# A change to a kernel

A Trainium2 kernel in raw Bass. Each change is traced through the code before it is run; then its result is given, and at the end why.

## The inputs

The reference program's inputs, by name, type and shape:

~~~text
x: float32 [4, 1024, 256]
ctx_1024: float32 [4, 77, 256]
g_xattn: float32 [1]
g_ffn: float32 [1]
L0_xattn_Wq: float32 [256, 256]
L0_xattn_Wk: float32 [256, 256]
L0_xattn_Wv: float32 [256, 256]
L0_xattn_Wo: float32 [256, 256]
L0_xattn_bq: float32 [256]
L0_xattn_bk: float32 [256]
L0_xattn_bv: float32 [256]
L0_xattn_bo: float32 [256]
L0_ffn_Wg: float32 [256, 8]
L0_ffn_W1: float32 [8, 256, 512]
L0_ffn_W2: float32 [8, 512, 256]
~~~

## The kernel

This version passes the check below. Parts that the changes do not touch are left out, as marked.

~~~python
from contextlib import ExitStack
import numpy as np
import concourse.bass as bass
# ... lines 4 to 9 stand in the diff
AX = mybir.AxisListType
P = 128
B, S, D = 4, 1024, 256
KEYS = 77
# ... lines 14 to 19 stand in the diff
HC = H // P
UNITS = 2 * NT
UH = HEADS // 2
UC = UH * KEYS
QH = UH // 2
QC = QH * KEYS
KC = -(-UC // P)
UPAD = KC * P
WIN = 3
VW = DH + 1
HEAD0 = [min(P * i // KEYS, UH - WIN) for i in range(KC)]
GT = 2
NG = NT // GT
# ... lines 33 to 38 stand in the diff
RL = 4
HW = 512
def constants():
    p = np.arange(P)[:, None]
    row = np.arange(P)[None, :]
    head = [(P * i + p) // KEYS for i in range(KC)]
    parts = {
        "ident": p == row,
# ... lines 47 to 57 stand in the diff
        at[name] = (cols, cols + a.shape[1])
        cols += a.shape[1]
    return np.concatenate([a.astype(np.float32) for a in parts.values()], 1), at
def build(nc, x, ctx_in, g_xattn, g_ffn, wq, wk, wv, wo, bq, bk, bv, bo, wg, w1, w2, consts, out):
    _, at = constants()
    x1_dram = nc.dram_tensor("x1_scratch", (N, D), F32).ap()
    xn2_dram = nc.dram_tensor("xn2_scratch", (N, D), F32).ap()
# ... lines 65 to 70 left out
    ctx = ExitStack()
    with ctx:
        def sem(name):
# ... lines 74 to 86 stand in the diff
        with ExitStack() as early:
            ctx_sb = place(early, "ctx_sb", [KEYS, B, D])
# ... lines 89 to 96 left out
        tile_w = place(ctx, "tile_w", [P, CHOICES, NT])
        gather_at = place(ctx, "gather_at", [P, NJ], I32)
        scatter_at = place(ctx, "scatter_at", [P, NJ], I32)
        expert_at = place(ctx, "expert_at", [1, NJ], I32)
        with ExitStack() as a:
# ... lines 102 to 115 left out
            xs = [place(a, f"xs{i}", [P, GT, D]) for i in range(XBUF)]
            xn = place(a, "xn", [P, GT, D])
            xnT = place(a, "xnT", [P, DC, GT * P])
# ... lines 119 to 122 left out
            qTlo = [place(a, f"qTlo{i}", [P, DC, GT * P], F32R) for i in range(2)]
            prob = [place(a, f"prob{i}", [P, UPAD]) for i in range(2)]
            probT = [place(a, f"probT{i}", [P, KC, P]) for i in range(2)]
# ... lines 126 to 132 stand in the diff
            st1 = place(a, "st1", [P, GT, 6])
            mv1 = place(a, "mv1", [P, GT, 2])
            ve1 = place(a, "ve1", [P, GT])
# ... lines 136 to 144 left out
            half = place(a, "half", [P, GT])
        w2lo = place(ctx, "w2lo", [P, E * HC * D], F32R)
        with ExitStack() as r:
# ... lines 148 to 175 stand in the diff
            xgThi = [place(m, f"xgThi{i}", [P, DC, P], F32R) for i in range(2)]
            xgTlo = [place(m, f"xgTlo{i}", [P, DC, P], F32R) for i in range(2)]
            hrelu = place(m, "hrelu", [P, H])
# ... lines 179 to 184 stand in the diff
        y_in = [w[:, i * YW:(i + 1) * YW].bitcast(F32).rearrange("p (t k d) -> p t k d", k=CHOICES, d=D)
                for w in (w1hi, w1lo) for i in range(E * EW // YW)]
        pair = [ctx.enter_context(nc.psum_tensor(f"pair{i}", [P, 2, HW], F32)) for i in range(4)]
        bank = [pair[i // 2][:, i % 2, :] for i in range(8)]
        t_bank = [bank[4], bank[5]]
        v_bank = bank[5][:, 2 * P:]
        shared_bank = [bank[6], bank[7]]
        d_const, d_ctx, d_wk, d_wv, d_wq, d_wo, d_bk, d_bq, d_bv, d_bo, d_gate = (
# ... lines 193 to 199 stand in the diff
        p_init, p_xb, p_wlo = (sem("p_" + n) for n in ("init", "xb", "wlo"))
        p_kblock, p_klo, p_wqo, v_bo, v_bvw, v_ctxT, t_bo, a_wq, a_wo = (
            sem(n) for n in ("p_kblock", "p_klo", "p_wqo", "v_bo", "v_bvw", "v_ctxT", "t_bo", "a_wq", "a_wo"))
        p_own, p_nr1, p_nr2, p_xnT, p_q = (sem("p_" + n) for n in ("own", "nr1", "nr2", "xnT", "q"))
        a_xn, a_xn2, a_xnTf, a_qf = (sem("a_" + n) for n in ("xn", "xn2", "xnTf", "qf"))
        v_bn1, v_bn2, v_max, v_recip, v_ones = (sem("v_" + n) for n in ("bn1", "bn2", "max", "recip", "ones"))
        t_ctx, t_k, t_v = (sem("t_" + n) for n in ("ctx", "k", "v"))
        t_xnT, t_q, t_score, t_probT, t_pv, t_attnT, t_wo, t_xn2T, t_logit = (
            sem("t_" + n) for n in ("xnT", "q", "score", "probT", "pv", "attnT", "wo", "xn2T", "logit"))
        a_tanh, a_ctxT, a_kT, a_khi = (sem("a_" + n) for n in ("tanh", "ctxT", "kT", "khi"))
        a_xnT, a_q, a_exp, a_probT, a_attnT, a_xn2T, a_whi = (
            sem("a_" + n) for n in ("xnT", "q", "exp", "probT", "attnT", "xn2T", "whi"))
        v_init, v_kblock, v_klo, v_vals, v_var1, v_sub, v_attn, v_attnT = (
# ... lines 213 to 219 stand in the diff
        d_ys = [sem(f"d_ys{i}") for i in range(2)]
        d_yin = [sem(f"d_yin{i}") for i in range(NT // CT)]
        d_out = sem("d_out")
# ... lines 223 to 229 stand in the diff
            return t if not odd and 0 <= t < NT else None
        def group_at(s, lead):
            g, off = divmod(s + lead, 2 * GT)
            return g if not off and 0 <= g < NG else None
        attnT_tile = lambda s: tile_at(s, 3)
        wo_tile = lambda s: tile_at(s, 4)
        norm2_stats = lambda s: tile_at(s, 5)
        norm2_apply = lambda s: tile_at(s, 6)
        xn2T_tile = lambda s: tile_at(s, 7)
        logit_tile = lambda s: tile_at(s, 8)
        norm1_stats = lambda s: group_at(s, 9)
# ... lines 241 to 249 stand in the diff
            for b in range(B):
# ... lines 251 to 253 left out
        def key_split(s):
            step = key_step(s)
            if step and step[0] == 0:
                return step
            step = key_step(s - 1)
            return step if step and step[0] else None
        def weight_piece(s):
            return s // 8 if s % 8 == 2 and 0 <= s // 8 < E else None
# ... lines 262 to 273 stand in the diff
        def key_block(b, c):
            return (kT[:, c, b * KEYS:(b + 1) * KEYS].unsqueeze(1).broadcast_to([P, UH, KEYS]),
                    C("kmask").unsqueeze(2).broadcast_to([P, UH, KEYS]))
        def ctx_copies(c):
            return (ctxT[:, c, :, :].rearrange("p b (r k) -> p b r k", k=KEYS),
                    bank[c][:, 0:B * KEYS].rearrange("p (b k) -> p b k", k=KEYS).unsqueeze(2).broadcast_to([P, B, 3, KEYS]))
# ... lines 280 to 286 stand in the diff
                    sp.wait_ge(d_x1[g % XBUF], 16 * GT * (g // XBUF))
                    sp.wait_ge(a_xn2, GT * (g - XBUF + 1))
                sp.dma_start(xs[g % XBUF][:, :, :], x_rows[:, GT * g:GT * g + GT, :]).then_inc(d_x[g % XBUF], 16)
# ... lines 290 to 303 left out
            for s in SLOTS:
# ... lines 305 to 308 left out
                if t is not None:
                    sp.wait_ge(v_x1, t + 1)
                    sp.dma_start(x1_rows[:, t, :], xs[t // GT % XBUF][:, t % GT, :]).then_inc(d_x1[t // GT % XBUF], 16)
# ... lines 312 to 333 stand in the diff
            for c in range(NT // CT):
                sp.dma_start(y_in[c], y_rows[:, c * CT:(c + 1) * CT, :, :]).then_inc(d_yin[c], 16)
# ... lines 336 to 340 left out
        def _(pool):
# ... lines 342 to 357 left out
            def link(ins):
                own[0] += 1
                ins.then_inc(p_own, 1)
                pool.wait_ge(p_own, own[0])
# ... lines 362 to 366 left out
            for s in SLOTS:
# ... lines 368 to 408 left out
                if k is not None:
                    pool.wait_ge(a_whi, k + 1)
# ... lines 411 to 425 stand in the diff
                pool.indirect_dma_start(xg[j % XG][:, :], None, xn2_dram[:, :],
                                        bass.IndirectOffsetOnAxis(ap=gather_at[:, j:j + 1], axis=0)).then_inc(d_xg[j % XG], 16)
            for j in range(XG - 1):
                gather(j)
            for j in range(NJ):
# ... lines 431 to 436 stand in the diff
        def _(act):
# ... lines 438 to 455 left out
            for s in SLOTS:
# ... lines 457 to 465 left out
                                   ACT.Copy).then_inc(a_probT, 1)
# ... lines 467 to 476 stand in the diff
                    act.wait_ge(t_xn2T, t + 1)
# ... lines 478 to 521 left out
                step = key_split(s)
# ... lines 523 to 531 left out
                k = weight_piece(s)
# ... lines 533 to 540 stand in the diff
            def store_y(j):
                act.wait_ge(t_y, j + 1)
                if j >= 2:
# ... lines 544 to 549 stand in the diff
                    act.wait_ge(t_hT, j + 1)
# ... lines 551 to 568 left out
        def _(pe):
# ... lines 570 to 585 left out
            for c in range(DC):
                for d in range(DC):
                    mm = pe.matmul(bank[2 + c][:, 0:B * KEYS], wk_sb[:, d, c * P:(c + 1) * P],
# ... lines 589 to 592 left out
            for d in range(DC):
                mm = pe.matmul(bank[6][:, 0:D], bv_wide[:, d, :], wo_sb[:, d, :], start=(d == 0), stop=(d == DC - 1))
# ... lines 595 to 597 left out
            shared_n = [0]
# ... lines 599 to 605 stand in the diff
                if u is not None:
# ... lines 607 to 617 left out
                    for j in range(2):
                        js = slice(j * QC, (j + 1) * QC)
                        mm = three_pass(pair[u % 2][:, j, 0:QC],
# ... lines 621 to 624 left out
                if t is not None:
                    take_shared()
# ... lines 627 to 633 stand in the diff
                    take_shared()
                    pe.wait_ge(a_xn2T, t + 1)
                    for c in range(DC):
# ... lines 637 to 642 stand in the diff
                    b = t // (NT // B)
# ... lines 644 to 646 left out
                    for i in range(KC):
                        mm = pe.matmul(v_bank[:, 0:UH * VW], probT[u % 2][:, i, :], vals[:, b, c, i, :],
# ... lines 649 to 651 left out
                if t is not None:
                    take_shared()
                    pe.wait_ge(v_attn, 2 * t + 2)
                    for c in range(DC):
                        mm = pe.transpose(shared_place["attnT", t][:, c * P:(c + 1) * P], attn[:, c * P:(c + 1) * P], ident)
# ... lines 657 to 686 left out
                if n is not None:
# ... lines 688 to 691 left out
                    for d in range(DC):
                        cols = wv_sb[:, d, :].rearrange("p (c h e) -> p c (h e)", c=2, e=DH)
                        mm = pe.matmul(dst, ctxT[:, d, b, at0:at0 + P], cols[:, :, HEAD0[i] * DH:(HEAD0[i] + WIN) * DH],
# ... lines 695 to 697 left out
                if u is not None:
# ... lines 699 to 701 left out
                    for i in range(KC):
                        tb = t_bank[i // 3]
                        if i == 3 and u:
                            pe.wait_ge(v_attn, u)
# ... lines 706 to 723 stand in the diff
            for j in range(-3, NJ + 1):
                if 0 <= j < NJ:
# ... lines 726 to 728 left out
                    for c in range(HC):
                        mm = pe.transpose(bank[2 + j % 2][:, c * P:(c + 1) * P], hsq[j % 2][:, c * P:(c + 1) * P], ident)
# ... lines 731 to 763 left out
        def _(dve):
            own = [0]
            def link(ins):
                own[0] += 1
                ins.then_inc(v_own, 1)
                dve.wait_ge(v_own, own[0])
# ... lines 770 to 781 left out
            dve.tensor_copy(bv_wide[:, :, :], bv_sb[:, :].unsqueeze(2).broadcast_to([P, DC, P])).then_inc(v_bvw, 1)
            dve.wait_ge(d_bo, 16)
            dve.wait_ge(t_bo, 1)
# ... lines 785 to 791 stand in the diff
                    dve.wait_ge(v_sub, u1)
# ... lines 793 to 798 stand in the diff
                    dve.bn_stats(st2[:, :], xs[t2 // GT % XBUF][:, t2 % GT, :]).then_inc(v_bn2, 1)
                if u1 is not None:
# ... lines 801 to 803 left out
                    dve.tensor_tensor(prob[u1 % 2][:, 0:UC].rearrange("p (j h k) -> p j h k", j=2, k=KEYS), scores,
                                      rowmax[:, :].rearrange("p (j h) -> p j h", j=2).unsqueeze(3)
                                      .broadcast_to([P, 2, QH, KEYS]), ALU.subtract).then_inc(v_sub, 1)
                if t2 is not None:
# ... lines 808 to 813 stand in the diff
                    dve.tensor_copy(logits[:, t, :], shared_place["logit", t][:, 0:E]).then_inc(v_logit, 1)
                u = unit(s - 1)
                if u is not None:
                    t, c = divmod(u, 2)
                    dve.wait_ge(t_pv, u + 1)
# ... lines 819 to 824 stand in the diff
                    dve.wait_ge(p_nr1, g)
# ... lines 826 to 829 left out
                if u is not None:
                    dve.wait_ge(v_recip, u + 1)
                    if c == 0 and t:
                        dve.wait_ge(t_attnT, t)
# ... lines 834 to 839 stand in the diff
                    dve.tensor_tensor(attnTlo[:, :, :], shared_place["attnT", t][:, 0:D].rearrange("p (c n) -> p c n", n=P),
                                      attnThi[:, :, :].bitcast(F32), ALU.subtract).then_inc(v_attnT, 1)
# ... lines 842 to 856 left out
                if t is not None:
                    x1 = xs[t // GT % XBUF][:, t % GT, :]
                    dve.wait_ge(t_wo, t + 1)
# ... lines 860 to 865 stand in the diff
                    dve.wait_ge(a_kT, c + 1)
                    dve.wait_ge(v_klo, c)
                    dve.tensor_tensor(kblock[:, :, :], *key_block(0, c), ALU.mult).then_inc(v_kblock, 1)
# ... lines 869 to 975 stand in the diff
                    dve.tensor_tensor(hTlo[j % 2][:, :, :].rearrange("p c n -> p (c n)"), bank[2 + j % 2][:, :],
                                      hThi[j % 2][:, :, :].rearrange("p c n -> p (c n)").bitcast(F32),
                                      ALU.subtract).then_inc(v_hT, 1)
# ... lines 979 to 984 left out
                if 0 <= j + 2 < NJ:
                    i = j + 2
                    dve.wait_ge(a_relu, i + 1)
# ... lines 988 to 994 stand in the diff
                    for i in range(CT):
                        t = c * CT + i
                        ins = dve.scalar_tensor_tensor(out=x1_all[:, t, :], in0=y_in[c][:, i, k, :],
# ... lines 998 to 1022 left out
~~~

## The check

Each version is built for the chip and then run in the instruction-level simulator with its race detector on. The run must end, and the outputs must be finite and agree with the reference within bounds. A version can fail by a data race, a semaphore race, a deadlock, NaN or inf, wrong values, a read of memory that it has not written, or a refusal by the build. The simulator fills memory that was never written with NaN and refuses most reads of bytes that still belong to an earlier tile.

## Change 1, to the kernel above

~~~diff
--- before.py
+++ after.py
@@ -4,6 +4,7 @@
 from concourse import mybir
 F32 = mybir.dt.float32
 F32R = mybir.dt.float32r
+BF16 = mybir.dt.bfloat16
 I32 = mybir.dt.int32
 ALU = mybir.AluOpType
 ACT = mybir.ActivationFunctionType
@@ -14,6 +15,7 @@
 HEADS, DH = 16, 16
 E, H = 8, 512
 EPS = 1e-5
+LOW = -3e38
 N = B * S
 NT = N // P
 DC = D // P
@@ -33,6 +35,7 @@
 GPB = NG // B
 CHOICES = 2
 NJ = (CHOICES * N + E * (P - 1)) // P
+NJE = NJ + NJ % 2
 NC = NT * CHOICES
 XBUF = 5
 XG = 9
@@ -47,11 +50,12 @@
         "before": p < row,
         "kmask": p // DH == np.arange(UH)[None, :],
         "vmask": np.concatenate([head[i] == HEAD0[i] + np.arange(WIN)[None, :] for i in range(KC)], 1),
+        "lowest": E - np.arange(E)[None, :] + 0 * p,
         "iota": row + 0 * p,
-        "token": P * np.arange(NT)[None, :] + p,
-        "spare": CHOICES * N + P * np.arange(NJ)[None, :] + p,
-        "lowest": E - np.arange(E)[None, :] + 0 * p,
-        "full": P * np.arange(NT)[None, :] + 0 * p,
+        "token": P * np.arange(NT)[None, :] + p + 1,
+        "spare": CHOICES * N + P * np.arange(NJ)[None, :] + p + CHOICES,
+        "upto": np.concatenate([np.arange(E)[None, :] <= e for e in range(E)]
+                               + [np.arange(E)[None, :] < e for e in range(E)], 1) + 0 * p,
     }
     at, cols = {}, 0
     for name, a in parts.items():
@@ -74,13 +78,23 @@
             return ctx.enter_context(nc.semaphore(name))
         def place(stack, name, shape, dt=F32):
             return stack.enter_context(nc.sbuf_tensor(name, shape, dt))
-        cst = place(ctx, "cst", [P, consts.shape[1]])
+        cst = place(ctx, "cst", [P, at["iota"][0]])
         C = lambda name: cst[:, at[name][0]:at[name][1]]
         ident = C("ident")
         ones = place(ctx, "ones", [P, P])
         logits = place(ctx, "logits", [P, NT, E])
         gates = place(ctx, "gates", [P, 2])
         tg = place(ctx, "tg", [P, 2])
+        pick = place(ctx, "pick", [P, CHOICES, NT, E], BF16)
+        best = place(ctx, "best", [P, CHOICES, NT])
+        rank = place(ctx, "rank", [P, CHOICES, NT])
+        chosen = place(ctx, "chosen", [P, GT, E])
+        masked = place(ctx, "masked", [P, GT, E])
+        key = place(ctx, "key", [P, GT])
+        both = place(ctx, "both", [P, GT, E])
+        place_te = place(ctx, "place_te", [P, GT, E])
+        placed = place(ctx, "placed", [P, CHOICES, GT, E])
+        count = place(ctx, "count", [P, E])
         w1hi = place(ctx, "w1hi", [P, E * DC * H], F32R)
         w1lo = place(ctx, "w1lo", [P, E * DC * H], F32R)
         EW = DC * H
@@ -126,7 +140,7 @@
             attn = place(a, "attn", [P, D])
             attnThi = place(a, "attnThi", [P, DC, P], F32R)
             attnTlo = place(a, "attnTlo", [P, DC, P], F32R)
-            xn2 = [place(a, f"xn2{i}", [P, D]) for i in range(2)]
+            xn2 = place(a, "xn2", [P, D])
             xn2T = place(a, "xn2T", [P, DC, P])
             rowmax = place(a, "rowmax", [P, UH])
             recip = place(a, "recip", [P, UH])
@@ -148,28 +162,27 @@
             raw2 = [place(r, f"raw2{i}", [P, EW]) for i in range(2)]
             PART = NT // 2
             onehot_row = [place(r, f"onehot_row{i}", [P, PART, P], F32R) for i in range(2)]
-            onehot_tile = [place(r, f"onehot_tile{i}", [P, PART, 2 * NJ], F32R) for i in range(2)]
+            onehot_tile = [place(r, f"onehot_tile{i}", [P, PART, NJE], F32R) for i in range(2)]
+            hit = [place(r, f"hit{i}", [P, PART, NJE]) for i in range(2)]
+            cst2 = place(r, "cst2", [P, consts.shape[1] - at["iota"][0]])
+            C2 = lambda name: cst2[:, at[name][0] - at["iota"][0]:at[name][1] - at["iota"][0]]
             ended = place(r, "ended", [1, NJ, E - 1])
-            TE = [P, NT, E]
-            lgm = place(r, "lgm", TE)
-            prob8 = place(r, "prob8", TE)
-            pick = [place(r, f"pick{i}", TE) for i in range(CHOICES)]
-            count = [place(r, f"count{i}", TE) for i in range(2)]
-            slot_te = place(r, "slot_te", TE)
-            totals = lgm
-            top = place(r, "top", [P, CHOICES, NT])
-            small = place(r, "small", [P, 4, NT])
-            slot = place(r, "slot", [P, CHOICES, NT])
-            slot_i = place(r, "slot_i", [P, NC], I32)
-            srow_i = place(r, "srow_i", [P, NC], I32)
-            stile_i = place(r, "stile_i", [P, NC], I32)
-            srow = place(r, "srow", [P, NC])
-            stile = place(r, "stile", [P, NC])
+            ended_n = place(r, "ended_n", [1, NJ])
+            picked = place(r, "picked", [P, CHOICES * NT, E])
+            rank_i = place(r, "rank_i", [P, NC], I32)
+            row_i = place(r, "row_i", [P, NC], I32)
+            tile_i = place(r, "tile_i", [P, NC], I32)
+            first_of = place(r, "first_of", [P, NC])
+            tile_of = place(r, "tile_of", [P, NC])
+            need_i = [place(r, f"need_i{i}", [P, E], I32) for i in range(2)]
             need = place(r, "need", [P, E])
-            first = [place(r, f"first{i}", [P, E]) for i in range(2)]
-            base = place(r, "base", [P, E])
-            listed = place(r, "listed", [P, 2 * NJ])
-            listf = place(r, "listf", [P, 3, NJ])
+            sums = place(r, "sums", [P, 2 * E, E])
+            bounds = place(r, "bounds", [P, 2 * E])
+            code0 = place(r, "code0", [P, NJ])
+            code = place(r, "code", [P, NJ])
+            second = place(r, "second", [P, NJ])
+            yrow = place(r, "yrow", [P, NJ])
+            empty = place(r, "empty", [P, NJ])
         with ExitStack() as m:
             x1_all = place(m, "x1_all", [P, NT, D])
             xg = [place(m, f"xg{i}", [P, D]) for i in range(XG)]
@@ -179,6 +192,9 @@
             hsq = [place(m, f"hsq{i}", [P, H]) for i in range(2)]
             hThi = [place(m, f"hThi{i}", [P, HC, P], F32R) for i in range(2)]
             hTlo = [place(m, f"hTlo{i}", [P, HC, P], F32R) for i in range(2)]
+            weight8 = place(m, "weight8", [P, NT, E])
+            weighed = place(m, "weighed", [P, CHOICES, NT, E])
+            total = place(m, "total", [P, NT])
             y_sb = [place(m, f"y_sb{i}", [P, D]) for i in range(2)]
             CT = 4
         YW = CT * CHOICES * D
@@ -193,7 +209,7 @@
             sem("d_" + n) for n in ("const", "ctx", "wk", "wv", "wq", "wo", "bk", "bq", "bv", "bo", "gate"))
         d_x = [sem(f"d_x{i}") for i in range(XBUF)]
         d_x1 = [sem(f"d_x1{i}") for i in range(XBUF)]
-        d_xn2 = [sem(f"d_xn2{i}") for i in range(2)]
+        d_xn2 = sem("d_xn2")
         d_raw = [sem(f"d_raw{i}") for i in range(2)]
         d_raw2 = [sem(f"d_raw2{i}") for i in range(2)]
         p_w2lo, a_w2hi = sem("p_w2lo"), sem("a_w2hi")
@@ -213,7 +229,9 @@
             sem("v_" + n) for n in ("init", "kblock", "klo", "vals", "var1", "sub", "attn", "attnT"))
         v_x1, v_var2, v_logit, v_own = (sem("v_" + n) for n in ("x1", "var2", "logit", "own"))
         a_own, a_prob8 = sem("a_own"), sem("a_prob8")
-        v_lgm, v_pick, v_row, v_tile, v_lists = (sem("v_" + n) for n in ("lgm", "pick", "row", "tile", "lists"))
+        v_tile, v_gather, v_lists, v_route, v_places = (
+            sem("v_" + n) for n in ("tile", "gather", "lists", "route", "places"))
+        d_cst2 = sem("d_cst2")
         t_rank, t_list = sem("t_rank"), sem("t_list")
         d_x1all = sem("d_x1all")
         d_xg = [sem(f"d_xg{i}") for i in range(XG)]
@@ -223,7 +241,7 @@
         t_xgT, t_h, t_hT, t_y = (sem("t_" + n) for n in ("xgT", "h", "hT", "y"))
         a_xgT, a_relu, a_hT, a_y = (sem("a_" + n) for n in ("xgT", "relu", "hT", "y"))
         v_xgT, v_hsq, v_hT, v_out = (sem("v_" + n) for n in ("xgT", "hsq", "hT", "out"))
-        SLOTS = range(-9, UNITS + 7)
+        SLOTS = range(-9, UNITS + 14)
         UB = UNITS // B
         def tile_at(s, lag):
             t, odd = divmod(s - lag, 2)
@@ -241,9 +259,10 @@
         norm1_apply = lambda s: group_at(s, 8)
         xnT_group = lambda s: group_at(s, 7)
         q_group = lambda s: group_at(s, 5)
+        count_group = lambda s: group_at(s, -14)
         def value_step(s):
             for b in range(B):
-                at_slots = [-9, -6, -5, -2, -1] if b == 0 else [UB * b - k for k in (10, 7, 6, 3, 2)]
+                at_slots = [-9, -6, -5, -2, -1] if b == 0 else [UB * b - k for k in (15, 11, 7, 4, 3)]
                 if s in at_slots:
                     return b * KC + at_slots.index(s)
         def key_step(s):
@@ -262,12 +281,27 @@
         def unit(u):
             return u if 0 <= u < UNITS else None
         def shared_steps(s):
-            steps = (("xn2T", xn2T_tile(s)), ("logit", logit_tile(s)), ("attnT", attnT_tile(s)), ("wo", wo_tile(s)),
-                     ("xnT", xnT_group(s)), ("q", q_group(s)), ("value", value_step(s)))
+            steps = (("xn2T", xn2T_tile(s)), ("logit", logit_tile(s)), ("count", count_group(s)),
+                     ("attnT", attnT_tile(s)), ("wo", wo_tile(s)), ("xnT", xnT_group(s)), ("q", q_group(s)), ("value", value_step(s)))
             return [step for step in steps if step[1] is not None]
         shared_order = [step for s in SLOTS for step in shared_steps(s)]
         shared_place = {step: shared_bank[n % 2] for n, step in enumerate(shared_order)}
         drained_by = {"xnT": a_xnTf, "q": a_qf, "attnT": v_attnT, "wo": v_x1, "xn2T": a_xn2T, "logit": v_logit, "value": v_vals}
+        first_steps = ["best0", "equal0", "lowest0", "key0", "pick0"]
+        second_steps = ["masked", "best1", "equal1", "lowest1", "key1", "pick1", "both"]
+        place_steps = [f"{what}{i}" for i in range(GT) for what in ("place", "count")]
+        rank_steps = ["placed", "rank"]
+        def route_plan(s):
+            plan = []
+            for lag, names in ((11, first_steps), (12, second_steps[:4]), (13, second_steps[4:]),
+                               (14, [None, None] + place_steps), (17, rank_steps)):
+                g = group_at(s, -lag)
+                if g is not None:
+                    plan += [name and (name, g) for name in names]
+            return plan
+        route_order = [step for s in SLOTS for step in route_plan(s) if step]
+        routed_at = {step: n + 2 for n, step in enumerate(route_order)}
+        ROUTED = 1 + len(route_order)
         x1_stores = [GT * len(range(i, NG, XBUF)) for i in range(XBUF)]
         def part_of(w, e):
             return w[:, e * EW:(e + 1) * EW]
@@ -280,7 +314,7 @@
         block = ctx.enter_context(nc.Block())
         @block.sync
         def _(sp):
-            sp.dma_start(cst[:, :], consts).then_inc(d_const, 16)
+            sp.dma_start(cst[:, :], consts[:, 0:at["iota"][0]]).then_inc(d_const, 16)
             sp.dma_start(wk_sb[:, :, :], wk.rearrange("(c p) n -> p c n", p=P)).then_inc(d_wk, 16)
             def load_x(g):
                 if g >= XBUF:
@@ -312,22 +346,22 @@
                 t = norm2_apply(s)
                 if t is not None:
                     sp.wait_ge(a_xn2, t + 1)
-                    sp.dma_start(xn2_dram[t * P:(t + 1) * P, :], xn2[t % 2][:, :]).then_inc(d_xn2[t % 2], 16)
+                    sp.dma_start(xn2_dram[t * P:(t + 1) * P, :], xn2[:, :]).then_inc(d_xn2, 16)
                     if t % GT == GT - 1 and t // GT + XBUF < NG:
                         load_x(t // GT + XBUF)
             sp.wait_ge(v_logit, NT)
             sp.wait_ge(p_wlo, E)
-            for i in range(2):
-                sp.wait_ge(d_xn2[i], 16 * (NT // 2))
+            sp.wait_ge(d_xn2, 16 * NT)
             for i in range(XBUF):
                 sp.wait_ge(d_x1[i], 16 * x1_stores[i])
+            sp.dma_start(cst2[:, :], consts[:, at["iota"][0]:]).then_inc(d_cst2, 16)
             for k in range(E):
                 if k >= 2:
                     sp.wait_ge(p_w2lo, k - 1)
                 sp.dma_start(raw2[k % 2][:, :].rearrange("p (c n) -> p c n", c=HC),
                              w2[k].rearrange("(c p) n -> p c n", p=P)).then_inc(d_raw2[k % 2], 16)
             sp.wait_ge(p_w2lo, E)
-            sp.wait_ge(v_lists, 1)
+            sp.wait_ge(v_places, 1)
             sp.dma_start(x1_all[:, :, :], x1_rows).then_inc(d_x1all, 16)
             for i in range(2):
                 sp.wait_ge(d_ys[i], 16 * len(range(i, NJ, 2)))
@@ -411,15 +445,14 @@
                     pool.tensor_tensor(part_of(w1lo, k), raw[k % 2][:, :], part_of(w1hi, k).bitcast(F32),
                                        ALU.subtract).then_inc(p_wlo, 1)
             pool.wait_ge(v_logit, NT)
-            for i in range(2):
-                pool.wait_ge(d_xn2[i], 16 * (NT // 2))
+            pool.wait_ge(d_xn2, 16 * NT)
             for i in range(XBUF):
                 pool.wait_ge(d_x1[i], 16 * x1_stores[i])
             for k in range(E):
                 pool.wait_ge(a_w2hi, k + 1)
                 pool.tensor_tensor(part_of(w2lo, k), raw2[k % 2][:, :], part_of(w2hi, k).bitcast(F32),
                                    ALU.subtract).then_inc(p_w2lo, 1)
-            pool.wait_ge(v_lists, 1)
+            pool.wait_ge(v_gather, 1)
             def gather(j):
                 if j >= XG:
                     pool.wait_ge(t_xgT, j - XG + 1)
@@ -431,6 +464,7 @@
                 if j + XG - 1 < NJ:
                     gather(j + XG - 1)
                 pool.wait_ge(a_y, j + 1)
+                pool.wait_ge(v_lists, 1)
                 pool.indirect_dma_start(y_dram[:, :], bass.IndirectOffsetOnAxis(ap=scatter_at[:, j:j + 1], axis=0),
                                         y_sb[j % 2][:, :], None).then_inc(d_ys[j % 2], 16)
         @block.scalar
@@ -467,10 +501,9 @@
                 t = norm2_apply(s)
                 if t is not None:
                     act.wait_ge(p_nr2, t + 1)
-                    if t >= 2:
-                        act.wait_ge(d_xn2[t % 2], 16 * (t // 2))
-                        act.wait_ge(t_xn2T, t - 1)
-                    act.activation(xn2[t % 2][:, :], xs[t // GT % XBUF][:, t % GT, :], ACT.Identity,
+                    act.wait_ge(d_xn2, 16 * t)
+                    act.wait_ge(t_xn2T, t)
+                    act.activation(xn2[:, :], xs[t // GT % XBUF][:, t % GT, :], ACT.Identity,
                                    bias=nr2[:, 0:1], scale=rs2[:, 0:1]).then_inc(a_xn2, 1)
                 t = xn2T_tile(s)
                 if t is not None:
@@ -533,8 +566,6 @@
                 if k is not None:
                     act.wait_ge(d_raw[k % 2], 16 * (k // 2 + 1))
                     act.activation(part_of(w1hi, k), raw[k % 2][:, :], ACT.Copy).then_inc(a_whi, 1)
-            act.wait_ge(v_lgm, 1)
-            act.activation(prob8[:, :, :], lgm[:, :, :], ACT.Exp).then_inc(a_prob8, 1)
             for k in range(E):
                 act.wait_ge(d_raw2[k % 2], 16 * (k // 2 + 1))
                 act.activation(part_of(w2hi, k), raw2[k % 2][:, :], ACT.Copy).then_inc(a_w2hi, 1)
@@ -544,6 +575,9 @@
                     act.wait_ge(d_ys[j % 2], 16 * (j // 2))
                 act.activation(y_sb[j % 2][:, :], bank[6 + j % 2][:, 0:D], ACT.Copy).then_inc(a_y, 1)
             for j in range(-3, NJ + 1):
+                if j == 3:
+                    act.wait_ge(v_route, ROUTED + 1)
+                    act.activation(weight8[:, :, :], weight8[:, :, :], ACT.Exp).then_inc(a_prob8, 1)
                 if 0 <= j - 2:
                     store_y(j - 2)
                 if 0 <= j < NJ:
@@ -599,7 +633,10 @@
             def take_shared():
                 if shared_n[0] >= 2:
                     what, n = shared_order[shared_n[0] - 2]
-                    pe.wait_ge(drained_by[what], n + 1)
+                    if what == "count":
+                        pe.wait_ge(v_route, routed_at[f"count{GT - 1}", n])
+                    else:
+                        pe.wait_ge(drained_by[what], n + 1)
                 shared_n[0] += 1
             for s in SLOTS:
                 u = unit(s + 2)
@@ -627,7 +664,7 @@
                     pe.wait_ge(a_xn2, t + 1)
                     for c in range(DC):
                         mm = pe.transpose(shared_place["xn2T", t][:, c * P:(c + 1) * P],
-                                          xn2[t % 2][:, c * P:(c + 1) * P], ident)
+                                          xn2[:, c * P:(c + 1) * P], ident)
                     mm.then_inc(t_xn2T, 1)
                 t = logit_tile(s)
                 if t is not None:
@@ -637,6 +674,15 @@
                         mm = pe.matmul(shared_place["logit", t][:, 0:E], xn2T[:, c, :], wg_sb[:, c, :],
                                        start=(c == 0), stop=(c == DC - 1))
                     mm.then_inc(t_logit, 1)
+                g = count_group(s)
+                if g is not None:
+                    take_shared()
+                    pe.wait_ge(v_route, routed_at["both", g])
+                    pickf = both[:, :, :].rearrange("p t e -> p (t e)")
+                    for i, rows_of in enumerate((C("before"), ones[:, :])):
+                        mm = pe.matmul(shared_place["count", g][:, i * GT * E:(i + 1) * GT * E], rows_of, pickf,
+                                       start=True, stop=True)
+                    mm.then_inc(t_rank, 1)
                 u = unit(s - 1)
                 if u is not None:
                     t, c = divmod(u, 2)
@@ -706,18 +752,14 @@
                         mm = pe.transpose(tb[:, (i % 3) * P:(i % 3 + 1) * P], prob[u % 2][:, i * P:(i + 1) * P], ident)
                         if i in (2, KC - 1):
                             mm.then_inc(t_probT, 1)
-            pe.wait_ge(v_pick, 1)
-            pickf = slot_te[:, :, :].rearrange("p t e -> p (t e)")
-            pe.matmul(bank[0][:, 0:NT * E], C("before"), pickf, start=True, stop=True)
-            pe.matmul(bank[1][:, 0:NT * E], ones[:, :], pickf, start=True, stop=True).then_inc(t_rank, 1)
             for q in range(NC // PART):
                 pe.wait_ge(v_tile, q + 1)
                 for i in range(PART):
                     n = q * PART + i
-                    mm = pe.matmul(bank[2 + n // NT][:, 0:2 * NJ], onehot_row[q % 2][:, i, :], onehot_tile[q % 2][:, i, :],
+                    mm = pe.matmul(bank[2 + n // NT][:, 0:NJE], onehot_row[q % 2][:, i, :], onehot_tile[q % 2][:, i, :],
                                    start=(n % NT == 0), stop=(n % NT == NT - 1))
                 mm.then_inc(t_list, 1)
-            pe.wait_ge(v_lists, 1)
+            pe.wait_ge(v_places, 1)
             pe.wait_ge(p_wlo, E)
             pe.wait_ge(p_w2lo, E)
             expert = [None] * NJ
@@ -785,7 +827,48 @@
             dve.wait_ge(a_tanh, 1)
             link(dve.tensor_tensor(bo_sb[:, :], bank[6][:, 0:D], bo_sb[:, :], ALU.add))
             dve.tensor_scalar(bo_sb[:, :], bo_sb[:, :], tg[:, 0:1], None, ALU.mult).then_inc(v_bo, 1)
+            def route_step(name, g):
+                ts = slice(g * GT, (g + 1) * GT)
+                kind, i = (name[:-1], int(name[-1])) if name[-1].isdigit() else (name, 0)
+                over_e = lambda a: a.unsqueeze(2).broadcast_to([P, GT, E])
+                values = masked[:, :, :] if i else logits[:, ts, :]
+                if kind == "best":
+                    return dve.tensor_reduce(best[:, i, ts], values, AX.X, ALU.max)
+                if kind == "equal":
+                    return dve.tensor_tensor(chosen[:, :, :], values, over_e(best[:, i, ts]), ALU.is_equal)
+                if kind == "lowest":
+                    return dve.tensor_tensor(chosen[:, :, :], chosen[:, :, :],
+                                             C("lowest").unsqueeze(1).broadcast_to([P, GT, E]), ALU.mult)
+                if kind == "key":
+                    return dve.tensor_reduce(key[:, :], chosen[:, :, :], AX.X, ALU.max)
+                if kind == "pick":
+                    return dve.tensor_tensor(pick[:, i, ts, :], chosen[:, :, :], over_e(key[:, :]), ALU.is_equal)
+                if kind == "masked":
+                    return dve.scalar_tensor_tensor(out=masked[:, :, :], in0=pick[:, 0, ts, :], scalar=LOW,
+                                                    in1=logits[:, ts, :], op0=ALU.mult, op1=ALU.add)
+                if kind == "both":
+                    dve.wait_ge(t_rank, g)
+                    return dve.tensor_tensor(both[:, :, :], pick[:, 0, ts, :], pick[:, 1, ts, :], ALU.add)
+                counts = shared_place["count", g][:, 0:2 * GT * E].rearrange("p (i t e) -> p i t e", i=2, e=E)
+                if kind == "place":
+                    dve.wait_ge(t_rank, g + 1)
+                    return dve.tensor_tensor(place_te[:, i, :], counts[:, 0, i, :], count[:, :], ALU.add)
+                if kind == "count":
+                    return dve.tensor_tensor(count[:, :], counts[:, 1, i, :], count[:, :], ALU.add)
+                if kind == "placed":
+                    return dve.tensor_tensor(placed[:, :, :, :], pick[:, :, ts, :], place_te[:, :, :].unsqueeze(1)
+                                             .broadcast_to([P, CHOICES, GT, E]), ALU.mult)
+                if kind == "rank":
+                    return dve.tensor_reduce(rank[:, :, ts], placed[:, :, :, :], AX.X, ALU.add)
+            dve.memset(count[:, :], 0.0).then_inc(v_route, 1)
             for s in SLOTS:
+                plan = route_plan(s)
+                def route_one():
+                    if plan and plan[0]:
+                        dve.wait_ge(v_route, routed_at[plan[0]] - 1)
+                        route_step(*plan[0]).then_inc(v_route, 1)
+                    if plan:
+                        plan.pop(0)
                 u1 = unit(s + 1)
                 if u1 is not None:
                     dve.wait_ge(t_score, u1 + 1)
@@ -793,6 +876,7 @@
                     scores = pair[u1 % 2][:, :, 0:QC].rearrange("p j (h k) -> p j h k", k=KEYS)
                     dve.tensor_reduce(rowmax[:, :].rearrange("p (j h) -> p j h", j=2), scores, AX.X,
                                       ALU.max).then_inc(v_max, 1)
+                route_one()
                 t2 = norm2_stats(s)
                 if t2 is not None:
                     dve.wait_ge(v_x1, t2 + 1)
@@ -808,6 +892,7 @@
                     dve.wait_ge(v_bn2, t2 + 1)
                     dve.wait_ge(p_nr2, t2)
                     dve.bn_aggr(mv2[:, :], st2[:, :]).then_inc(v_var2, 1)
+                route_one()
                 t = logit_tile(s)
                 if t is not None:
                     dve.wait_ge(t_logit, t + 1)
@@ -819,6 +904,7 @@
                     dve.wait_ge(v_attn, u)
                     pv = v_bank[:, 0:UH * VW].rearrange("p (h e) -> p h e", e=VW)
                     dve.reciprocal(recip[:, :], pv[:, :, DH]).then_inc(v_recip, 1)
+                route_one()
                 g = norm1_stats(s)
                 if g is not None:
                     dve.wait_ge(d_x[g % XBUF], 16 * (g // XBUF + 1))
@@ -834,6 +920,7 @@
                     dve.tensor_tensor(attn[:, c * P:(c + 1) * P].rearrange("p (h e) -> p h e", e=DH),
                                       pv[:, :, 0:DH], recip[:, :].unsqueeze(2).broadcast_to([P, UH, DH]),
                                       ALU.mult).then_inc(v_attn, 1)
+                route_one()
                 t = attnT_tile(s)
                 if t is not None:
                     dve.wait_ge(a_attnT, t + 1)
@@ -860,6 +947,7 @@
                     dve.wait_ge(p_xb, t // GT + 1)
                     dve.scalar_tensor_tensor(out=x1, in0=shared_place["wo", t][:, 0:D], scalar=tg[:, 0:1], in1=x1,
                                              op0=ALU.mult, op1=ALU.add).then_inc(v_x1, 1)
+                route_one()
                 step = key_step(s)
                 if step and step[0] == 0:
                     c = step[1]
@@ -869,107 +957,77 @@
                     dve.wait_ge(a_khi, c + 1)
                     dve.tensor_tensor(klo[0][:, c, :], kblock[:, :, :].rearrange("p h k -> p (h k)"),
                                       khi[0][:, c, :].bitcast(F32), ALU.subtract).then_inc(v_klo, 1)
-            TE = [P, NT, E]
-            over_e = lambda a: a.unsqueeze(2).broadcast_to(TE)
-            over_t = lambda a: a.unsqueeze(1).broadcast_to(TE)
+                while plan:
+                    route_one()
             tt = lambda *a: link(dve.tensor_tensor(*a))
             ts = lambda *a: link(dve.tensor_scalar(*a))
+            dve.wait_ge(v_route, ROUTED)
             dve.wait_ge(v_logit, NT)
             dve.wait_ge(p_wlo, E)
-            for i in range(2):
-                dve.wait_ge(d_xn2[i], 16 * (NT // 2))
+            dve.wait_ge(d_xn2, 16 * NT)
             for i in range(XBUF):
                 dve.wait_ge(d_x1[i], 16 * x1_stores[i])
-            best, second, key, tmp = top[:, 0, :], top[:, 1, :], small[:, 0, :], small[:, 1, :]
-            def choose(values, best_of, chosen):
-                link(dve.tensor_reduce(best_of, values, AX.X, ALU.max))
-                tt(chosen, values, over_e(best_of), ALU.is_equal)
-                tt(chosen, chosen, over_t(C("lowest")), ALU.mult)
-                link(dve.tensor_reduce(key, chosen, AX.X, ALU.max))
-                tt(chosen, chosen, over_e(key), ALU.is_equal)
-            choose(logits[:, :, :], best, pick[0][:, :, :])
-            dve.tensor_tensor(lgm[:, :, :], logits[:, :, :], over_e(best), ALU.subtract).then_inc(v_lgm, 1)
-            dve.wait_ge(v_lgm, 1)
-            link(dve.tensor_reduce(tmp, lgm[:, :, :], AX.X, ALU.min))
-            ts(tmp, tmp, 2.0, -1.0, ALU.mult, ALU.add)
-            tt(count[0][:, :, :], pick[0][:, :, :], over_e(tmp), ALU.mult)
-            tt(count[0][:, :, :], count[0][:, :, :], lgm[:, :, :], ALU.add)
-            choose(count[0][:, :, :], second, pick[1][:, :, :])
-            dve.tensor_tensor(slot_te[:, :, :], pick[0][:, :, :], pick[1][:, :, :], ALU.add).then_inc(v_pick, 1)
-            dve.wait_ge(a_prob8, 1)
-            link(dve.tensor_reduce(small[:, 2, :], prob8[:, :, :], AX.X, ALU.add))
-            link(dve.reciprocal(small[:, 2, :], small[:, 2, :]))
-            tt(prob8[:, :, :], prob8[:, :, :], over_e(small[:, 2, :]), ALU.mult)
-            for k in range(CHOICES):
-                tt(count[1][:, :, :], prob8[:, :, :], pick[k][:, :, :], ALU.mult)
-                link(dve.tensor_reduce(tile_w[:, k, :], count[1][:, :, :], AX.X, ALU.add))
-            tt(small[:, 3, :], tile_w[:, 0, :], tile_w[:, 1, :], ALU.add)
-            ts(small[:, 3, :], small[:, 3, :], 1e-8, None, ALU.add)
-            link(dve.reciprocal(small[:, 3, :], small[:, 3, :]))
-            tt(tile_w[:, :, :], tile_w[:, :, :], small[:, 3, :].unsqueeze(1).broadcast_to([P, CHOICES, NT]), ALU.mult)
-            ts(tile_w[:, :, :], tile_w[:, :, :], tg[:, 1:2], None, ALU.mult)
-            dve.wait_ge(t_rank, 1)
-            of_tile = totals[:, :, :]
-            link(dve.tensor_copy(of_tile.rearrange("p t e -> p (t e)"), bank[1][:, 0:NT * E]))
-            link(dve.tensor_copy(count[0][:, :, :], of_tile))
-            src, dst = count
-            step = 1
-            while step < NT:
-                link(dve.tensor_copy(dst[:, 0:step, :], src[:, 0:step, :]))
-                tt(dst[:, step:, :], src[:, step:, :], src[:, :NT - step, :], ALU.add)
-                src, dst = dst, src
-                step *= 2
-            tt(dst[:, :, :], over_t(src[:, NT - 1, :]), over_e(C("full")), ALU.is_gt)
-            link(dve.tensor_reduce(need[:, :], dst[:, :, :].rearrange("p t e -> p e t"), AX.X, ALU.add))
-            link(dve.tensor_copy(first[0][:, :], need[:, :]))
-            f, f2 = first
-            step = 1
-            while step < E:
-                link(dve.tensor_copy(f2[:, 0:step], f[:, 0:step]))
-                tt(f2[:, step:], f[:, step:], f[:, :E - step], ALU.add)
-                f, f2 = f2, f
-                step *= 2
-            tt(ended[:, :, :], f[0:1, 0:E - 1].unsqueeze(1).broadcast_to([1, NJ, E - 1]),
-               C("iota")[0:1, 0:NJ].unsqueeze(2).broadcast_to([1, NJ, E - 1]), ALU.is_le)
-            link(dve.tensor_reduce(listf[0:1, 0, :], ended[:, :, :], AX.X, ALU.add))
-            ts(expert_at[:, :], listf[0:1, 0, :], float(EW), None, ALU.mult)
-            tt(f2[:, :], f[:, :], need[:, :], ALU.subtract)
-            ts(base[:, :], f2[:, :], float(P), None, ALU.mult)
-            tt(src[:, :, :], src[:, :, :], of_tile, ALU.subtract)
-            tt(src[:, :, :], src[:, :, :], over_t(base[:, :]), ALU.add)
-            tt(src[:, :, :], src[:, :, :], bank[0][:, 0:NT * E].rearrange("p (t e) -> p t e", e=E), ALU.add)
-            for k in range(CHOICES):
-                tt(dst[:, :, :], src[:, :, :], pick[k][:, :, :], ALU.mult)
-                link(dve.tensor_reduce(slot[:, k, :], dst[:, :, :], AX.X, ALU.add))
-            link(dve.tensor_copy(slot_i[:, :], slot[:, :, :].rearrange("p k t -> p (k t)")))
-            ts(srow_i[:, :], slot_i[:, :], P - 1, None, ALU.bitwise_and)
-            ts(stile_i[:, :], slot_i[:, :], P.bit_length() - 1, None, ALU.logical_shift_right)
-            link(dve.tensor_copy(srow[:, :], srow_i[:, :]))
-            link(dve.tensor_copy(stile[:, :], stile_i[:, :]))
+            dve.wait_ge(d_cst2, 16)
+            ts(need_i[0][:, :], count[:, :], float(P - 1), None, ALU.add)
+            ts(need_i[1][:, :], need_i[0][:, :], P.bit_length() - 1, None, ALU.logical_shift_right)
+            link(dve.tensor_copy(need[:, :], need_i[1][:, :]))
+            tt(sums[:, :, :], C2("upto").rearrange("p (n e) -> p n e", e=E),
+               need[:, :].unsqueeze(1).broadcast_to([P, 2 * E, E]), ALU.mult)
+            link(dve.tensor_reduce(bounds[:, :], sums[:, :, :], AX.X, ALU.add))
+            dve.tensor_copy(rank_i[:, :], rank[:, :, :].rearrange("p k t -> p (k t)"))
+            tt(picked[:, :, :], pick[:, :, :, :].rearrange("p k t e -> p (k t) e"),
+               bounds[:, E:2 * E].unsqueeze(1).broadcast_to([P, NC, E]), ALU.mult)
+            dve.tensor_scalar(row_i[:, :], rank_i[:, :], P - 1, None, ALU.bitwise_and)
+            dve.tensor_scalar(tile_i[:, :], rank_i[:, :], P.bit_length() - 1, None, ALU.logical_shift_right)
+            link(dve.tensor_reduce(first_of[:, :], picked[:, :, :], AX.X, ALU.add))
+            tt(tile_of[:, :], first_of[:, :], tile_i[:, :], ALU.add)
             for q in range(NC // PART):
                 ns = slice(q * PART, (q + 1) * PART)
                 if q >= 2:
                     dve.wait_ge(t_list, q - 1)
-                dve.tensor_tensor(onehot_row[q % 2][:, :, :], srow[:, ns].unsqueeze(2).broadcast_to([P, PART, P]),
-                                  C("iota").unsqueeze(1).broadcast_to([P, PART, P]), ALU.is_equal)
-                hit = onehot_tile[q % 2][:, :, NJ:2 * NJ]
-                tt(hit, stile[:, ns].unsqueeze(2).broadcast_to([P, PART, NJ]),
-                   C("iota")[:, 0:NJ].unsqueeze(1).broadcast_to([P, PART, NJ]), ALU.is_equal)
+                hit_ins = dve.tensor_tensor(hit[q % 2][:, :, :], tile_of[:, ns].unsqueeze(2).broadcast_to([P, PART, NJE]),
+                                            C2("iota")[:, 0:NJE].unsqueeze(1).broadcast_to([P, PART, NJE]), ALU.is_equal)
+                own[0] += 1
+                hit_ins.then_inc(v_own, 1)
+                dve.tensor_tensor(onehot_row[q % 2][:, :, :], row_i[:, ns].unsqueeze(2).broadcast_to([P, PART, P]),
+                                  C2("iota").unsqueeze(1).broadcast_to([P, PART, P]), ALU.is_equal)
                 t0 = q * PART % NT
-                dve.tensor_tensor(onehot_tile[q % 2][:, :, 0:NJ], hit.bitcast(F32),
-                                  C("token")[:, t0:t0 + PART].unsqueeze(2).broadcast_to([P, PART, NJ]),
+                dve.wait_ge(v_own, own[0])
+                dve.tensor_tensor(onehot_tile[q % 2][:, :, :], hit[q % 2][:, :, :],
+                                  C2("token")[:, t0:t0 + PART].unsqueeze(2).broadcast_to([P, PART, NJE]),
                                   ALU.mult).then_inc(v_tile, 1)
             dve.wait_ge(t_list, NC // PART)
-            link(dve.tensor_copy(listed[:, :], bank[2][:, 0:2 * NJ]))
-            tok, filled, row = listf[:, 0, :], listf[:, 1, :], listf[:, 2, :]
-            tt(tok, listed[:, 0:NJ], bank[3][:, 0:NJ], ALU.add)
-            tt(filled, listed[:, NJ:2 * NJ], bank[3][:, NJ:2 * NJ], ALU.add)
-            link(dve.scalar_tensor_tensor(out=row, in0=tok, scalar=2.0, in1=bank[3][:, NJ:2 * NJ], op0=ALU.mult, op1=ALU.add))
-            ts(filled, filled, -1.0, 1.0, ALU.mult, ALU.add)
-            tt(filled, filled, C("spare"), ALU.mult)
-            tt(row, row, filled, ALU.add)
-            link(dve.tensor_copy(gather_at[:, :], tok))
-            dve.tensor_copy(scatter_at[:, :], row).then_inc(v_lists, 1)
+            dve.tensor_scalar(second[:, :], bank[3][:, 0:NJ], 0.0, None, ALU.is_gt)
+            link(dve.tensor_copy(code0[:, :], bank[2][:, 0:NJ]))
+            tt(code[:, :], code0[:, :], bank[3][:, 0:NJ], ALU.add)
+            dve.tensor_scalar(gather_at[:, :], code[:, :], -1.0, 0.0, ALU.add, ALU.max).then_inc(v_gather, 1)
+            dve.tensor_scalar(empty[:, :], code[:, :], 0.0, None, ALU.is_equal)
+            link(dve.scalar_tensor_tensor(out=yrow[:, :], in0=code[:, :], scalar=float(CHOICES), in1=second[:, :],
+                                          op0=ALU.mult, op1=ALU.add))
+            tt(empty[:, :], empty[:, :], C2("spare"), ALU.mult)
+            dve.scalar_tensor_tensor(out=scatter_at[:, :], in0=yrow[:, :], scalar=-float(CHOICES), in1=empty[:, :],
+                                     op0=ALU.add, op1=ALU.add).then_inc(v_lists, 1)
+            tt(ended[:, :, :], bounds[0:1, 0:E - 1].unsqueeze(1).broadcast_to([1, NJ, E - 1]),
+               C2("iota")[0:1, 0:NJ].unsqueeze(2).broadcast_to([1, NJ, E - 1]), ALU.is_le)
+            link(dve.tensor_reduce(ended_n[:, :], ended[:, :, :], AX.X, ALU.add))
+            dve.tensor_scalar(expert_at[:, :], ended_n[:, :], float(EW), None, ALU.mult).then_inc(v_places, 1)
+            over_e = lambda a: a.unsqueeze(2).broadcast_to([P, NT, E])
+            def exp_sum():
+                dve.wait_ge(a_prob8, 1)
+                return dve.tensor_reduce(total[:, :], weight8[:, :, :], AX.X, ALU.add)
+            weigh = {0: lambda: dve.tensor_tensor(weight8[:, :, :], logits[:, :, :], over_e(best[:, 0, :]), ALU.subtract),
+                     4: exp_sum,
+                     5: lambda: dve.reciprocal(total[:, :], total[:, :]),
+                     6: lambda: dve.tensor_tensor(weight8[:, :, :], weight8[:, :, :], over_e(total[:, :]), ALU.mult),
+                     7: lambda: dve.tensor_tensor(weighed[:, :, :, :], pick[:, :, :, :], weight8[:, :, :].unsqueeze(1)
+                                                  .broadcast_to([P, CHOICES, NT, E]), ALU.mult),
+                     8: lambda: dve.tensor_reduce(tile_w[:, :, :], weighed[:, :, :, :], AX.X, ALU.add),
+                     9: lambda: dve.tensor_tensor(total[:, :], tile_w[:, 0, :], tile_w[:, 1, :], ALU.add),
+                     10: lambda: dve.tensor_scalar(total[:, :], total[:, :], 1e-8, None, ALU.add),
+                     11: lambda: dve.reciprocal(total[:, :], total[:, :]),
+                     12: lambda: dve.tensor_tensor(tile_w[:, :, :], tile_w[:, :, :],
+                                                   total[:, :].unsqueeze(1).broadcast_to([P, CHOICES, NT]), ALU.mult),
+                     13: lambda: dve.tensor_scalar(tile_w[:, :, :], tile_w[:, :, :], tg[:, 1:2], None, ALU.mult)}
             for j in range(-3, NJ):
                 if 0 <= j:
                     dve.wait_ge(a_hT, j + 1)
@@ -988,7 +1046,11 @@
                     if i >= 2:
                         dve.wait_ge(t_hT, i - 1)
                     dve.tensor_tensor(hsq[i % 2][:, :], bank[i % 2][:, :], hrelu[:, :], ALU.mult).then_inc(v_hsq, 1)
+                if j in weigh:
+                    dve.wait_ge(v_route, ROUTED + sorted(weigh).index(j))
+                    weigh[j]().then_inc(v_route, 1)
             dve.wait_ge(d_x1all, 16)
+            dve.wait_ge(v_route, ROUTED + len(weigh))
             for c in range(NT // CT):
                 dve.wait_ge(d_yin[c], 16)
                 for k in range(CHOICES):
~~~

### Trace

1. Hunks in order.
   - Constants: `BF16`, `LOW`, and `NJE = NJ + NJ % 2`. NT = 32, NJ = 9208 // 128 = 71, NJE = 72, NC = 64, NG = 16, PART = 16, ROUTED = 1 + 16·18 = 289.
   - Table reordered: `cst` keeps the columns before "iota", and the rest moves to `cst2`, loaded late on `d_cst2`.
   - New persistent routing buffers (`pick` in bf16, `best`, `rank`, `chosen`, `masked`, `key`, `both`, `place_te`, `placed`, `count`).
   - `xn2` and `d_xn2` become single.
   - Scope r is rewritten (`hit`, `cst2`, `sums`, `bounds`, ...). Scope m gains `weight8`, `weighed`, `total`.
   - Semaphores: `v_gather`, `v_route`, `v_places`, `d_cst2` in; `v_lgm`, `v_pick`, `v_row` out.
   - SLOTS end at 77, `value_step` moves, and "count" joins the shared-bank order.
   - SP, Pool, ACT, PE and DVE code follow.

2. Routing chain on DVE. The memset of `count` makes `v_route` 1. Step n waits for `routed_at - 1` = n + 1 and raises it to n + 2. `route_order` is built by the same `route_plan(s)`, None entries are skipped in both, and `while plan: route_one()` empties the rest. Group 0: slot 11 best0..pick0, slots 12 and 13 the second choice, slot 14 place/count, slot 17 placed/rank. Group 15 ends at slot 77, the last slot. Every step waits for the one before, so reuse of `chosen`, `masked`, `key` and `place_te` is serial: place_te of group 0 is read in slot 17 and rewritten in slot 18.

3. Does best0 read `logits` too early? Tile 2g+1 is copied at slot 2(2g+1)+8 = 4g+10 and best0 runs at 4g+11 with a wait on `v_route` only. For g = 0, slot 10 issues the reciprocal after the copy, and `dve.wait_ge(v_recip, u + 1)` follows. The Trainium skill's PSUM page calls the VectorE queue strict FIFO, and its VectorE page says one intervening DVE op removes the stale read. For g = 15, slot 70 has no unit; its plan is [None, None, place0, count0, place1, count1] of group 14. The two Nones fall before the copy, place0 comes after it, and count0 waits for place0. best0 is then behind that chain. Closed.

4. PE count step. At slot 4g+14 it waits for `routed_at["both", g]`, raised by DVE in slot 4g+13. The next `both` waits `t_rank >= g`, so PE has read the earlier one. DVE place steps wait `t_rank >= g + 1`. The outputs use columns 0:16 and 16:32 of one shared bank, both with start=True; only bits are cleared by the second, and nothing accumulates, so the first data stays.

5. Bank reuse and deadlock. At slot 14 the order is logit, count, wo, then slot 15's xn2T. wo waits for the logit drain; xn2T waits for count1 of group 0. DVE reaches count1 after t_pv and t_wo of slot 14, both issued by PE before slot 15. Count itself needs DVE slot 13 only. The code order logit, count, attnT, wo matches `shared_steps`. No cycle.

6. Value slots for b = 1 become 1, 5, 9, 12, 13. Numbers b·5 + index still rise with s (after -1 comes 1), and `vals` is indexed by b, so no reuse. Last is 13, before unit 16. In slot 9 value follows attnT and xnT and waits for attnT's drain, in the same DVE slot. Closed as far as the printed lines go; the value drain itself is left out.

7. Single `xn2`. ACT for tile t waits `d_xn2 >= 16*t` and `t_xn2T >= t`. SP issues store t after `a_xn2 >= t + 1`, so only one store is in flight and 16·t can be met only by complete stores. Slot 2t+6 of ACT needs PE slot 2t+5 and SP's store at slot 2t+4; neither needs ACT slot 2t+6.

8. Overlap of r and m, bytes from the common base.
   - r: raw2 0–8192, onehot_row to 24576, onehot_tile to 33792, hit to 43008, cst2 to 44444, small buffers to about 52.1K.
   - m: x1_all 0–32768, xg to 41984, xgThi from 41984.

   Gathers now start at `v_gather`, earlier than the lists end. xg covers 32768–41984: the end of onehot_tile[1] and most of hit. DVE has waited `t_list` = 4, so PE has finished, and hit's last DVE read precedes. `cst2`, still read for "spare", begins at 43008. Does xgThi hit it? Its writers follow PE's transposes, behind `pe.wait_ge(v_places, 1)`, DVE's last r instruction. x1_all also waits `v_places` and `p_w2lo`. Scatter waits `v_lists`. Closed.

9. `cst2` load over phase a. SP waits for v_logit 32, p_wlo 8, all xn2 and x1 stores; the last logit lies behind the attention and norm2 work. ACT loses its `v_lgm` wait, but each `w2hi` write waits `d_raw2`, issued by SP after those waits. DVE waits `d_cst2` before C2 reads. `C("before")` and `C("lowest")` stay in `cst`. The writer of `ones` is left out.

10. Values.
    - ceil(count/128) is (count + 127) >> 7 on int32. `upto` gives inclusive bounds, then exclusive, so `first_of` is the expert's first tile.
    - rank is 0/1 picks times (rows before + earlier tiles), so it is unique per expert.
    - Code is token + 1; gather max(code - 1, 0). Scatter: 2·code + second - 2; when empty, 0 - 2 + spare + 2 = spare.
    - 4096 is a power of two, so float32r needs no more bits than 4095 did.
    - masked is 0·LOW + logit or about -3e38, finite.
    - Column 71 of `hit` matches no tile.

11. One-hot loop. At q = 0 hit raises `v_own`, onehot_row follows, and the wait precedes onehot_tile. `row_i` and `tile_i` are unlinked but precede a linked reduce on the FIFO. `rank_i` precedes the linked `picked`. At q = 2 the wait `t_list >= 1` frees both slots; at q = 3, 2. `v_tile` covers onehot_row by order.

12. Operands. bf16 and int32 tensors join fp32 ones on DVE; the skill's VectorE pages have stream elements converted to fp32, with integers exact below 2^24. Each instruction has one PSUM input: code0 is copied before adding bank[3]. No sum is written in bf16; `pick` is a comparison result. Four-dimensional patterns match the kept `prob` subtract.

13. Weights. weigh[0] at j = 0 waits 289; ACT's Exp at j = 3 waits 290; DVE at j = 4 waits 290 and `a_prob8`. Keys 0, 4..13 make 11; j = 13 waits 299 and the end waits 300. The Exp's own wait at j = 3 needs DVE only through j = 0. `tile_w` is ready before its use as a scalar.

14. Space. Phase a: about +1960 for routing, -1052 for cst, -1024 for xn2. Scope r shrinks. Phase m grows by about 4.1K; the persistent total cannot be formed, since allocations are left out.

15. No fault found. The riskiest new access is the gather into xg while DVE still uses r; it closes by xg ending at 41984 below cst2 at 43008, and by `dve.wait_ge(t_list, NC // PART)` before `v_gather`. The remaining doubt is space in m and the unprinted lines. The forecast is a pass.

Verdict before the run: it passes the check (chance of passing: 82 in 100).

### Result

The version passed the check.

## Why change 1 passed

A near version deadlocked:

~~~text
DeadlockException: Deadlock detected!
simulate(): machine quiescent with 16 timeline(s) still parked — deadlock:
  Core 0: DVE waits for PE, PE waits for DVE.
  Core 0: DVE is stuck at I-11780 (TensorTensor, kernel.py:935): t_v (Sem156) is 9 and must be >= 10. PE I-4127 (Matmult, kernel.py:740) would add 1, but comes 1 instruction after I-4126, where PE is stuck; 10 more instructions would add to it.
  Core 0: PE is stuck at I-4126 (Matmult, kernel.py:740): v_route (Sem194) is 15 and must be >= 17. DVE I-11786 (TensorTensor, kernel.py:855) would add 1, but comes 4 instructions after I-11780, where DVE is stuck; 284 more instructions would add to it.
[cut]
~~~

From that version to this one:

~~~diff
--- before.py
+++ after.py
@@ -263,5 +263,5 @@
         def value_step(s):
             for b in range(B):
-                at_slots = [-9, -6, -5, -2, -1] if b == 0 else [UB * b - k for k in (10, 7, 6, 3, 2)]
+                at_slots = [-9, -6, -5, -2, -1] if b == 0 else [UB * b - k for k in (15, 11, 7, 4, 3)]
                 if s in at_slots:
                     return b * KC + at_slots.index(s)
~~~

The riskiest spot is the shared-bank order in slot 14. `take_shared` makes PE wait for the drain of the step two places earlier. With KC = 5, the near version's `(10, 7, 6, 3, 2)` puts value steps of b = 1 in slots 6, 9, 10, 13 and 14. Slot 14 then runs logit, count, wo, value, so value 9 waits for count's drain: `v_route` must reach `routed_at["count1", 0]` = 17. In DVE's slot, count0 (15) is followed by the value drain, whose code is left out, and only then place1 (16) and count1 (17). That drain needs `t_v` 10, which value 9 raises. The message shows exactly this: `v_route` 15 against 17, `t_v` 9 against 10.

`(15, 11, 7, 4, 3)` gives slots 1, 5, 9, 12, 13 and the same plus 16 for later b. Count runs at 4g+14, and no value step in the count range shares that remainder modulo 4. The step now waiting for count is xn2T in slot 15, after DVE's whole slot 14 can run. In slot 12 value waits for logit, in slot 9 for attnT; DVE drains both earlier in the same slot. The rule comes from the code; the message confirms it.

On a chip. No chip run of this version is shown, and a pass in the simulator leaves that open.

The trace in hindsight. The forecast was right. Step 5 decided it: slot 14 is "logit, count, wo, then slot 15's xn2T", so no value step waits for count's drain. Step 6 lists the new slots but never tests value against count, the reason for the move.

Step 11 is false in "`t_list >= 1` frees both slots": at q = 2 it frees slot 0 only; slot 1 is freed at q = 3 by `t_list >= 2`. Of step 14's "about 4.1K", `weight8` 1024, `weighed` 2048 and `total` 128 make 3200 bytes.

Steps 6, 9 and 14 rested partly on left-out lines: the value drain, the writer of `ones`, the persistent total. The pass settles the space doubt and the checker's view of the overlap in step 8.

To carry over. When a new step enters a two-bank rotation, find which step now waits for its drain, and check that the draining engine can reach that drain without first waiting on that same step.
